# A change to a kernel

A Trainium2 kernel in Tile. Each change is traced through the code before it is run; then its result is given, and at the end why.

## The inputs

From the reference program:

~~~python
kernel_name = 'mk_seq_postln_d1_jaxref_r4_a0e41a'
_drawn_inputs = setup_inputs
def setup_inputs(seed: int=0):
    np.random.seed(seed)
    _w = jnp.asarray
    def _L0_attn_setup():
        import jax, jax.numpy as jnp
        import numpy as np
        D_MODEL, D_STATE, D_CONV, EXPAND = (256, 16, 4, 2)
        D_INNER = EXPAND * D_MODEL
        BATCH, SEQ = (2, 1024)
        key = jax.random.key(seed)
        ks = jax.random.split(key, 6)
        s = 0.02
        return {'input_tensor': jax.random.normal(ks[0], (BATCH, SEQ, D_MODEL), jnp.float32), 'W_in': jax.random.normal(ks[1], (D_MODEL, 2 * D_INNER), jnp.float32) * s, 'conv_w': jax.random.normal(ks[2], (D_INNER, 1, D_CONV), jnp.float32) * s, 'conv_b': jnp.zeros((D_INNER,), jnp.float32), 'W_x': jax.random.normal(ks[3], (D_INNER, 2 * D_STATE + 1), jnp.float32) * s, 'A_log': jnp.log(jnp.arange(1, D_STATE + 1, dtype=jnp.float32)), 'D_param': jnp.ones((D_INNER,), jnp.float32), 'W_out': jax.random.normal(ks[4], (D_INNER, D_MODEL), jnp.float32) * s}
    _L0_attn_in = _L0_attn_setup()
    def _L0_ffn_setup():
        import jax, jax.numpy as jnp
        import numpy as np
        D_MODEL, D_FF, N_EXP = (256, 1024, 8)
        key = jax.random.key(seed)
        ks = jax.random.split(key, 8)
        s = lambda fan_in: 1.0 / np.sqrt(fan_in)
        x = jax.random.normal(ks[0], (4, 512, D_MODEL), dtype=jnp.float32)
        Wr = jax.random.uniform(ks[1], (N_EXP, D_MODEL), jnp.float32, -s(D_MODEL), s(D_MODEL))
        br = jax.random.uniform(ks[2], (N_EXP,), jnp.float32, -s(D_MODEL), s(D_MODEL))
        W1 = jax.random.uniform(ks[3], (N_EXP, D_FF, D_MODEL), jnp.float32, -s(D_MODEL), s(D_MODEL))
        b1 = jax.random.uniform(ks[4], (N_EXP, D_FF), jnp.float32, -s(D_MODEL), s(D_MODEL))
        W2 = jax.random.uniform(ks[5], (N_EXP, D_MODEL, D_FF), jnp.float32, -s(D_FF), s(D_FF))
        b2 = jax.random.uniform(ks[6], (N_EXP, D_MODEL), jnp.float32, -s(D_FF), s(D_FF))
        return {'x': x, 'Wr': Wr, 'br': br, 'W1': W1, 'b1': b1, 'W2': W2, 'b2': b2}
    _L0_ffn_in = _L0_ffn_setup()
    _d = {'L0_attn_input_tensor': _L0_attn_in['input_tensor'], 'L0_attn_W_in': _L0_attn_in['W_in'], 'L0_attn_conv_w': _L0_attn_in['conv_w'], 'L0_attn_conv_b': _L0_attn_in['conv_b'], 'L0_attn_W_x': _L0_attn_in['W_x'], 'L0_attn_A_log': _L0_attn_in['A_log'], 'L0_attn_D_param': _L0_attn_in['D_param'], 'L0_attn_W_out': _L0_attn_in['W_out'], 'L0_ffn_Wr': _L0_ffn_in['Wr'], 'L0_ffn_br': _L0_ffn_in['br'], 'L0_ffn_W1': _L0_ffn_in['W1'], 'L0_ffn_b1': _L0_ffn_in['b1'], 'L0_ffn_W2': _L0_ffn_in['W2'], 'L0_ffn_b2': _L0_ffn_in['b2']}
    _x0 = _d['L0_attn_input_tensor']
    _d['L0_attn_input_tensor'] = jax.random.normal(jax.random.fold_in(jax.random.key(seed), 1), (1, 4096, 256), dtype=_x0.dtype)
    del _x0
    return _d
def setup_inputs(seed=0):
    import zlib
    import numpy as np
    out = dict(_drawn_inputs(seed))
    spreads = {'L0_attn_conv_b': (0.0, 0.354), 'L0_attn_D_param': (1.0, 0.6)}
    factors = {'L0_attn_W_in': 3.15,
     'L0_attn_conv_w': 8.0,
     'L0_attn_W_x': 8.0,
     'L0_attn_A_log': 8.0,
     'L0_attn_W_out': 2.937,
     'L0_ffn_b1': 4.035,
     'L0_ffn_b2': 3.17}
    for name, (base, spread) in spreads.items():
        noise = np.random.default_rng([zlib.crc32(name.encode()), seed]).standard_normal(out[name].shape)
        drawn = base * np.exp(spread * noise) if base else spread * noise
        out[name] = jnp.asarray(drawn.astype(out[name].dtype))
    for name, factor in factors.items():
        out[name] = (out[name] * factor).astype(out[name].dtype)
    return out
~~~

## The kernel

This version passes the check below.

~~~python
from contextlib import ExitStack
import concourse.bass as bass
import concourse.tile as tile
from concourse import mybir
from concourse._compat import with_exitstack
from concourse.masks import make_identity
F32 = mybir.dt.float32
I32 = mybir.dt.int32
BF16 = mybir.dt.bfloat16
AF = mybir.ActivationFunctionType
ALU = mybir.AluOpType
AX = mybir.AxisListType
PSUM = bass.MemoryType.PSUM
DRAM = bass.MemoryType.DRAM
P = 128
T, D = 4096, 256
DI, NS, KC = 512, 16, 4
NE, FF = 8, 1024
TB = 512
NB = T // TB
JT = TB // P
NT = T // P
DC = D // P
CC = DI // P
FC = FF // P
NSB = (T + NE * (P - 1)) // P
EARLY = {n: -(-(n * TB - NE * (P - 1)) // P) for n in (4, 6)}
AHEAD = 2
EPS = 1e-5
XW = 2 * NS + 1
O2 = DC * FF
OB = O2 + FC * D
OC = OB + FC
WROW = OC + D
RD, RB, RC = 0, 32, 64
NR = RC + NS
LOG_TERMS = 7
@with_exitstack
def mamba_moe(
    ctx: ExitStack,
    tc: tile.TileContext,
    x: bass.AP,
    xT: bass.AP,
    W_in: bass.AP,
    conv_w: bass.AP,
    conv_b: bass.AP,
    W_x: bass.AP,
    A_log: bass.AP,
    D_param: bass.AP,
    W_out: bass.AP,
    WrT: bass.AP,
    br: bass.AP,
    experts: bass.AP,
    out: bass.AP,
):
    nc = tc.nc
    const = ctx.enter_context(tc.tile_pool(name="const", bufs=1))
    dram = ctx.enter_context(tc.tile_pool(name="dram", bufs=1, space=DRAM))
    ps = ctx.enter_context(tc.tile_pool(name="ps", bufs=3, space=PSUM))
    def bank(tag, name, bufs=None):
        return ps.tile([P, 512], F32, tag=tag, name=name, bufs=bufs)
    x1d = dram.tile([T, D], F32, name="x1d")
    x1e = {n: dram.tile([n * TB, D], F32, name=f"x1e{n}") for n in EARLY}
    lists = dram.tile([NE * T, 1], F32, name="lists")
    win = const.tile([P, DC, 2 * DI], F32, name="win")
    for dc in range(DC):
        nc.sync.dma_start(win[:, dc, :], W_in[dc * P : (dc + 1) * P, :])
    cw = const.tile([P, CC, KC], F32, name="cw")
    nc.scalar.dma_start(cw, conv_w.rearrange("(c p) k -> p c k", p=P))
    cb = const.tile([P, CC], F32, name="cb")
    nc.scalar.dma_start(cb, conv_b)
    dp = const.tile([P, CC], F32, name="dp")
    nc.scalar.dma_start(dp, D_param)
    wx = const.tile([P, CC, XW], F32, name="wx")
    nc.scalar.dma_start(wx, W_x.rearrange("(c p) n -> p c n", p=P))
    al = const.tile([NS, 1], F32, name="al")
    nc.scalar.dma_start(al, A_log)
    wout = const.tile([P, CC, D], F32, name="wout")
    nc.scalar.dma_start(wout, W_out.rearrange("(c p) d -> p c d", p=P))
    wr = const.tile([P, DC, NE], F32, name="wr")
    nc.scalar.dma_start(wr, WrT.rearrange("(c p) e -> p c e", p=P))
    brb = const.tile([P, NE], F32, name="brb")
    nc.scalar.dma_start(brb, br.to_broadcast([P, NE]))
    ident = const.tile([P, P], F32, name="ident")
    make_identity(nc, ident)
    ones = const.tile([P, P], F32, name="ones")
    nc.gpsimd.memset(ones, 1.0)
    nega = const.tile([NS, 1], F32, name="nega")
    nc.scalar.activation(nega, al, AF.Exp)
    nc.vector.tensor_scalar(nega, nega, -1.0, None, ALU.mult)
    def iota(shape, pattern, base, channel, name):
        t = const.tile(shape, F32, name=name)
        nc.gpsimd.iota(
            t, pattern=pattern, base=base, channel_multiplier=channel,
            allow_small_or_imprecise_dtypes=True,
        )
        return t
    back = iota([P, NE], [[-1, NE]], NE, 0, "back")
    region = iota([P, NE], [[T, NE]], 0, 0, "region")
    part = iota([P, 1], [[0, 1]], 0, 1, "part")
    tok = iota([P, NT], [[P, NT]], 0, 1, "tok")
    first = iota([P, 1], [[0, 1]], 0, P, "first")
    free = const.tile([P, NE * T // P], F32, name="free")
    nc.gpsimd.memset(free, float(T))
    nc.scalar.dma_start(lists.rearrange("(p k) one -> p (k one)", p=P), free)
    tri = const.tile([P, P], F32, name="tri")
    nc.gpsimd.affine_select(
        tri, ones, pattern=[[1, P]], compare_op=ALU.is_gt, fill=0.0, base=0,
        channel_multiplier=-1,
    )
    trib = const.tile([P, P], BF16, name="trib")
    nc.vector.tensor_copy(trib, tri)
    oneb = const.tile([P, P], BF16, name="oneb")
    nc.vector.tensor_copy(oneb, ones)
    ones8 = const.tile([P, NE], F32, name="ones8")
    nc.gpsimd.memset(ones8, 1.0)
    earlier = const.tile([P, NT + 1, NE], BF16, name="earlier")
    nc.gpsimd.memset(earlier, 0.0)
    def layernorm(pool, rows, n, done, name):
        mv = pool.tile([P, n, 2], F32, tag="mv", name=f"mv{name}")
        for j in range(n):
            st = pool.tile([P, 6], F32, tag="st", name=f"st{name}_{j}")
            nc.vector.bn_stats(st, rows[:, j, :])
            nc.vector.bn_aggr(mv[:, j, :], st)
        sd = pool.tile([P, n], F32, tag="sd", name=f"sd{name}")
        nc.vector.tensor_scalar(sd, mv[:, :, 1], EPS, None, ALU.add)
        nc.scalar.activation(sd, sd, AF.Sqrt)
        nc.vector.reciprocal(sd, sd)
        for j in range(n):
            nc.vector.tensor_scalar(
                done[:, j, :], rows[:, j, :], mv[:, j, 0:1], sd[:, j : j + 1],
                ALU.subtract, ALU.mult,
            )
    index = {}
    taken = const.tile([P, NE], F32, name="taken")
    nc.gpsimd.memset(taken, 0.0)
    r1 = ctx.enter_context(tc.tile_pool(name="r1", bufs=1))
    def table(b0, nb, columns, source, final):
        def small(tag, shape, dtype=F32):
            return r1.tile([P, *shape], dtype, tag=tag, name=f"{tag}{b0}")
        widx = const.tile([P, nb], I32, name=f"widx{b0}")
        gidx = const.tile([P, nb], I32, name=f"gidx{b0}")
        sidx = const.tile([P, nb], I32, name=f"sidx{b0}")
        for b in range(nb):
            index[b0 + b] = source, *(t[:, b : b + 1] for t in (widx, gidx, sidx))
        pn = bank("tr", f"pn{b0}", 2)
        nc.tensor.matmul(
            pn[:, 0:NE], lhsT=oneb, rhs=earlier[:, columns, :], start=True, stop=True
        )
        up = small("up", [NE], I32)
        nc.vector.tensor_scalar(
            up, pn[:, 0:NE], float(P - 1) if final else 0.0, None, ALU.add
        )
        nc.vector.tensor_scalar(up, up, -P, None, ALU.bitwise_and)
        whole = small("whole", [NE])
        nc.vector.tensor_tensor(whole, up, taken, ALU.subtract)
        ends = small("ends", [NE])
        nc.vector.tensor_tensor_scan(ends, ones8, whole, 0.0, ALU.mult, ALU.add)
        starts = small("starts", [NE])
        nc.vector.tensor_tensor(starts, ends, whole, ALU.subtract)
        shift = small("shift", [NE])
        nc.vector.tensor_tensor(shift, region, starts, ALU.subtract)
        nc.vector.tensor_tensor(shift, shift, taken, ALU.add)
        full = ends[:, NE - 1 : NE]
        at = small("at", [1])
        nc.vector.scalar_tensor_tensor(at, full, -float(P), first, ALU.add, ALU.min)
        past = small("past", [NE])
        nc.vector.tensor_scalar(past, ends, at, None, ALU.is_le)
        here = small("here", [NE])
        nc.vector.scalar_tensor_tensor(here, starts, at, past, ALU.is_le, ALU.subtract)
        nc.vector.tensor_tensor(here, here, shift, ALU.mult)
        row = small("row", [1])
        nc.vector.tensor_reduce(row, here, AX.X, ALU.add)
        nc.vector.tensor_scalar(row, row, at, 1.0 / P, ALU.add, ALU.mult)
        rowi = small("rowi", [1], I32)
        nc.vector.tensor_copy(rowi, row)
        ids = small("ids", [P])
        nc.gpsimd.indirect_dma_start(
            out=ids[0:nb, :], out_offset=None,
            in_=lists.rearrange("(r p) one -> r (p one)", p=P),
            in_offset=bass.IndirectOffsetOnAxis(ap=rowi[0:nb, :], axis=0),
        )
        eb = small("eb", [1])
        nc.vector.tensor_reduce(eb, past, AX.X, ALU.add)
        ebw = small("ebw", [P])
        nc.vector.tensor_copy(ebw, eb.to_broadcast([P, P]))
        pe = bank("tr", f"pb{b0}", 2)
        nc.tensor.transpose(pe[:, 0:P], ebw, ident)
        wrow = small("wrow", [nb])
        nc.vector.tensor_scalar(wrow, pe[:, 0:nb], float(P), part, ALU.mult, ALU.add)
        nc.vector.tensor_copy(widx, wrow)
        if final:
            over = small("over", [1])
            nc.vector.tensor_scalar(over, first, full, float(T), ALU.is_ge, ALU.mult)
            nc.vector.tensor_scalar(ids[0:nb, :], ids[0:nb, :], over[0:nb, :], None, ALU.max)
        else:
            left = small("left", [NE])
            nc.vector.tensor_scalar(left, starts, -1.0, float(nb * P), ALU.mult, ALU.add)
            nc.vector.scalar_tensor_tensor(left, left, 0.0, whole, ALU.max, ALU.min)
            nc.vector.tensor_tensor(taken, taken, left, ALU.add)
        pi = bank("tr", f"pi{b0}", 2)
        nc.tensor.transpose(pi[:, 0:nb], ids[0:nb, :], ident[0:nb, 0:nb])
        nc.vector.tensor_copy(sidx, pi[:, 0:nb])
        idc = small("idc", [nb])
        nc.vector.tensor_scalar(idc, pi[:, 0:nb], float(T - 1), None, ALU.min)
        nc.vector.tensor_copy(gidx, idc)
    m2 = ctx.enter_context(tc.tile_pool(name="m2", bufs=2))
    m3 = ctx.enter_context(tc.tile_pool(name="m3", bufs=3))
    def fetch(b):
        xg = m3.tile([P, D], F32, tag="xg", name=f"xg{b}", bufs=4)
        nc.gpsimd.indirect_dma_start(
            out=xg, out_offset=None, in_=index[b][0],
            in_offset=bass.IndirectOffsetOnAxis(ap=index[b][2], axis=0),
        )
        we = m3.tile([P, WROW], F32, tag="we", name=f"we{b}")
        nc.gpsimd.indirect_dma_start(
            out=we, out_offset=None, in_=experts,
            in_offset=bass.IndirectOffsetOnAxis(ap=index[b][1], axis=0),
        )
        return xg, we
    def hidden(b, xg, we):
        px = bank("tr", f"pg{b}", 2)
        for dc in range(DC):
            nc.tensor.transpose(
                px[:, dc * P : (dc + 1) * P], xg[:, dc * P : (dc + 1) * P], ident
            )
        xgT = m2.tile([P, DC * P], F32, tag="xgT", name=f"xgT{b}")
        nc.vector.tensor_copy(xgT, px[:, 0 : DC * P])
        hT = m2.tile([P, FC, P], F32, tag="hT", name=f"hT{b}")
        for half in range(2):
            ph = bank("mm", f"ph{b}_{half}")
            fcs = range(half * FC // 2, (half + 1) * FC // 2)
            for n, fc in enumerate(fcs):
                for dc in range(DC):
                    at = dc * FF + fc * P
                    nc.tensor.matmul(
                        ph[:, n * P : (n + 1) * P], lhsT=we[:, at : at + P],
                        rhs=xgT[:, dc * P : (dc + 1) * P],
                        start=(dc == 0), stop=(dc == DC - 1),
                    )
            for n, fc in enumerate(fcs):
                bias = we[:, OB + fc : OB + fc + 1]
                if half == 0:
                    nc.scalar.activation(hT[:, fc, :], ph[:, n * P : (n + 1) * P], AF.Relu, bias=bias)
                else:
                    nc.vector.tensor_scalar(
                        hT[:, fc, :], ph[:, n * P : (n + 1) * P], bias, 0.0, ALU.add, ALU.max
                    )
        return hT
    def close(b, xg, we, hT):
        xs = m2.tile([P, D], F32, tag="xs", name=f"xs{b}")
        nc.vector.tensor_tensor(xs, xg, we[:, OC : OC + D], ALU.add)
        py = bank("o", f"pe{b}")
        for fc in range(FC):
            at = O2 + fc * D
            nc.tensor.matmul(
                py[:, 0:D], lhsT=hT[:, fc, :], rhs=we[:, at : at + D],
                start=(fc == 0), stop=(fc == FC - 1),
            )
        r = m2.tile([P, 1, D], F32, tag="r", name=f"r{b}")
        nc.vector.tensor_tensor(r[:, 0, :], py[:, 0:D], xs, ALU.add)
        y = m3.tile([P, 1, D], F32, tag="y", name=f"y{b}")
        layernorm(m2, r, 1, y, f"m{b}")
        nc.gpsimd.indirect_dma_start(
            out=out, out_offset=bass.IndirectOffsetOnAxis(ap=index[b][3], axis=0),
            in_=y[:, 0, :], in_offset=None, bounds_check=T - 1, oob_is_err=False,
        )
    fetched, hid = {}, {}
    def prefetch(b):
        for ahead in range(b, min(b + AHEAD, NSB - 1) + 1):
            if ahead in index and ahead not in fetched:
                fetched[ahead] = fetch(ahead)
    def step(b):
        prefetch(b)
        if b < NSB:
            hid[b] = hidden(b, *fetched[b])
        if b >= 1:
            close(b - 1, *fetched[b - 1], hid.pop(b - 1))
    with tc.tile_pool(name="a2", bufs=2) as a2, tc.tile_pool(name="a3", bufs=3) as a3:
        def project(i, before):
            xTb = a2.tile([P, DC, TB], F32, tag="xTb", name=f"xTb{i}")
            nc.sync.dma_start(
                xTb, xT[:, i * TB : (i + 1) * TB].rearrange("(c p) t -> p c t", p=P)
            )
            xc = a2.tile([P, CC, KC - 1 + TB], F32, tag="xc", name=f"xc{i}")
            cv = a3.tile([P, CC, TB], F32, tag="cv", name=f"cv{i}")
            sg = a3.tile([P, CC, TB], F32, tag="sg", name=f"sg{i}")
            if before is None:
                nc.gpsimd.memset(xc[:, :, 0 : KC - 1], 0.0)
            else:
                nc.gpsimd.tensor_copy(xc[:, :, 0 : KC - 1], before[:, :, TB : TB + KC - 1])
            for c in range(2 * CC):
                pm = bank("mm", f"pm{i}_{c}")
                for dc in range(DC):
                    nc.tensor.matmul(
                        pm, lhsT=win[:, dc, c * P : (c + 1) * P], rhs=xTb[:, dc, :],
                        start=(dc == 0), stop=(dc == DC - 1),
                    )
                if c >= CC:
                    nc.scalar.activation(sg[:, c - CC, :], pm, AF.Silu)
                    continue
                nc.scalar.copy(xc[:, c, KC - 1 :], pm)
                acc = a3.tile([P, TB], F32, tag="acc", name=f"acc{i}_{c}")
                nc.vector.tensor_scalar(
                    acc, xc[:, c, KC - 1 :], cw[:, c, KC - 1 : KC], cb[:, c : c + 1],
                    ALU.mult, ALU.add,
                )
                for k in range(KC - 1):
                    nc.vector.scalar_tensor_tensor(
                        acc, xc[:, c, k : k + TB], cw[:, c, k : k + 1], acc, ALU.mult, ALU.add
                    )
                nc.scalar.activation(cv[:, c, :], acc, AF.Silu)
            return xc, cv, sg
        def scan(i, cv, hbefore):
            xb = a2.tile([P, JT, D], F32, tag="xb", name=f"xb{i}")
            nc.sync.dma_start(
                xb, x[i * TB : (i + 1) * TB, :].rearrange("(j p) d -> p j d", p=P)
            )
            px = bank("tr", f"px{i}", 2)
            pxv = px[:, 0 : JT * XW].rearrange("p (j n) -> p j n", n=XW)
            for j in range(JT):
                for c in range(CC):
                    nc.tensor.matmul(
                        pxv[:, j, :], lhsT=cv[:, c, j * P : (j + 1) * P], rhs=wx[:, c, :],
                        start=(c == 0), stop=(c == CC - 1),
                    )
            xd = a2.tile([P, JT, XW], F32, tag="xd", name=f"xd{i}")
            nc.scalar.copy(xd, pxv)
            x0 = a2.tile([P, JT], F32, tag="x0", name=f"x0{i}")
            nc.vector.tensor_copy(x0, xd[:, :, 0])
            e = a2.tile([P, JT], F32, tag="e", name=f"e{i}")
            nc.vector.scalar_tensor_tensor(e, x0, -1.0, x0, ALU.mult, ALU.min)
            nc.scalar.activation(e, e, AF.Exp)
            s = a2.tile([P, JT], F32, tag="s", name=f"s{i}")
            nc.vector.tensor_scalar(s, e, 2.0, None, ALU.add)
            nc.vector.reciprocal(s, s)
            nc.vector.tensor_tensor(s, s, e, ALU.mult)
            w = a2.tile([P, JT], F32, tag="w", name=f"w{i}")
            nc.vector.tensor_tensor(w, s, s, ALU.mult)
            q = a2.tile([P, JT], F32, tag="q", name=f"q{i}")
            nc.vector.tensor_scalar(q, w, 1.0 / (2 * LOG_TERMS + 1), None, ALU.mult)
            for k in range(LOG_TERMS - 1, 0, -1):
                nc.vector.scalar_tensor_tensor(q, q, 1.0 / (2 * k + 1), w, ALU.add, ALU.mult)
            nc.vector.scalar_tensor_tensor(q, q, 1.0, s, ALU.add, ALU.mult)
            nc.vector.tensor_scalar(x0, x0, 0.0, None, ALU.max)
            delta = a2.tile([P, JT], F32, tag="delta", name=f"delta{i}")
            nc.vector.scalar_tensor_tensor(delta, q, 2.0, x0, ALU.mult, ALU.add)
            sr = a2.tile([P, JT, NR], F32, tag="sr", name=f"sr{i}")
            nc.gpsimd.memset(sr, 0.0)
            dwide = delta.unsqueeze(2).to_broadcast([P, JT, NS])
            nc.vector.tensor_copy(sr[:, :, RD : RD + NS], dwide)
            nc.vector.tensor_tensor(sr[:, :, RB : RB + NS], xd[:, :, 1 : 1 + NS], dwide, ALU.mult)
            nc.vector.tensor_copy(sr[:, :, RC : RC + NS], xd[:, :, 1 + NS : XW])
            pt = bank("tr", f"pt{i}", 2)
            for j in range(JT):
                nc.tensor.transpose(pt[0:NR, j * P : (j + 1) * P], sr[:, j, :], ident)
            dA = a2.tile([NS, TB], F32, tag="dA", name=f"dA{i}", bufs=1)
            nc.scalar.activation(dA, pt[RD : RD + NS, :], AF.Exp, scale=nega)
            dBx = a2.tile([NS, TB], F32, tag="dBx", name=f"dBx{i}", bufs=1)
            nc.vector.tensor_tensor(dBx, pt[RB : RB + NS, :], cv[0:NS, 0, :], ALU.mult)
            h = a2.tile([NS, TB], F32, tag="h", name=f"h{i}")
            nc.vector.tensor_tensor_scan(
                h, dA, dBx, 0.0 if hbefore is None else hbefore[:, TB - 1 : TB],
                ALU.mult, ALU.add,
            )
            hC = a2.tile([NS, TB], F32, tag="hC", name=f"hC{i}")
            nc.vector.tensor_tensor(hC, pt[RC : RC + NS, :], h, ALU.mult)
            return xb, h, hC
        def finish(i, xb, cv, sg, hC):
            py = bank("o", f"py{i}")
            nc.tensor.matmul(py, lhsT=ones[0:NS, :], rhs=hC, start=True, stop=True)
            for c in range(CC):
                nc.vector.scalar_tensor_tensor(
                    cv[:, c, :], cv[:, c, :], dp[:, c : c + 1], py, ALU.mult, ALU.add
                )
                eng = nc.vector if c % 2 else nc.gpsimd
                eng.tensor_tensor(sg[:, c, :], cv[:, c, :], sg[:, c, :], ALU.mult)
            for jj in range(0, JT, 2):
                po = bank("o", f"po{i}_{jj}")
                for j in (jj, jj + 1):
                    for c in range(CC):
                        nc.tensor.matmul(
                            po[:, (j - jj) * D : (j - jj + 1) * D],
                            lhsT=sg[:, c, j * P : (j + 1) * P], rhs=wout[:, c, :],
                            start=(c == 0), stop=(c == CC - 1),
                        )
                nc.vector.tensor_tensor(
                    xb[:, jj : jj + 2, :], po.rearrange("p (j d) -> p j d", d=D),
                    xb[:, jj : jj + 2, :], ALU.add,
                )
            x1 = a2.tile([P, JT, D], F32, tag="x1", name=f"x1{i}")
            layernorm(a2, xb, JT, x1, f"a{i}")
            for to in (x1d, *(x1e[n] for n in EARLY if i < n)):
                nc.sync.dma_start(
                    to[i * TB : (i + 1) * TB, :].rearrange("(j p) d -> p j d", p=P), x1
                )
            return x1
        def choose(i, x1):
            x1T = a2.tile([P, DC, TB], F32, tag="x1T", name=f"x1T{i}", bufs=1)
            for dc in range(DC):
                px = bank("tr", f"pxT{i}_{dc}", 2)
                for j in range(JT):
                    nc.tensor.transpose(
                        px[:, j * P : (j + 1) * P], x1[:, j, dc * P : (dc + 1) * P], ident
                    )
                nc.scalar.copy(x1T[:, dc, :], px)
            pl = bank("tr", f"pl{i}", 2)
            plv = pl[:, 0 : JT * NE].rearrange("p (j e) -> p j e", e=NE)
            for j in range(JT):
                for dc in range(DC):
                    nc.tensor.matmul(
                        plv[:, j, :], lhsT=x1T[:, dc, j * P : (j + 1) * P], rhs=wr[:, dc, :],
                        start=(dc == 0), stop=(dc == DC - 1),
                    )
            lg = a2.tile([P, JT, NE], F32, tag="lg", name=f"lg{i}")
            nc.vector.tensor_tensor(
                lg, plv, brb.unsqueeze(1).to_broadcast([P, JT, NE]), ALU.add
            )
            return lg
        def place(i, lg):
            best = a2.tile([P, JT], F32, tag="best", name=f"best{i}")
            nc.vector.tensor_reduce(best, lg, AX.X, ALU.max)
            nc.vector.tensor_tensor(
                lg, lg, best.unsqueeze(2).to_broadcast([P, JT, NE]), ALU.is_equal
            )
            backw = back.unsqueeze(1).to_broadcast([P, JT, NE])
            nc.vector.tensor_tensor(lg, lg, backw, ALU.mult)
            nc.vector.tensor_reduce(best, lg, AX.X, ALU.max)
            oh = a2.tile([P, JT, NE], BF16, tag="oh", name=f"oh{i}")
            nc.vector.tensor_tensor(
                oh, backw, best.unsqueeze(2).to_broadcast([P, JT, NE]), ALU.is_equal
            )
            for j in range(JT):
                at = i * JT + j
                nc.vector.tensor_tensor(
                    earlier[:, at + 1, :], earlier[:, at, :], oh[:, j, :], ALU.add
                )
            pr = bank("tr", f"pr{i}", 2)
            prv = pr[:, 0 : JT * NE]
            nc.tensor.matmul(
                prv, lhsT=trib, rhs=oh.rearrange("p j e -> p (j e)"), start=True, stop=False
            )
            nc.tensor.matmul(
                prv, lhsT=oneb,
                rhs=earlier[:, i * JT : (i + 1) * JT, :].rearrange("p j e -> p (j e)"),
                start=False, stop=True,
            )
            rk = a2.tile([P, JT, NE], F32, tag="rk", name=f"rk{i}")
            nc.vector.tensor_tensor(
                rk, prv.rearrange("p (j e) -> p j e", e=NE),
                region.unsqueeze(1).to_broadcast([P, JT, NE]), ALU.add,
            )
            nc.vector.tensor_tensor(rk, rk, oh, ALU.mult)
            nc.vector.tensor_reduce(best, rk, AX.X, ALU.add)
            at = a2.tile([P, JT], I32, tag="at", name=f"at{i}")
            nc.vector.tensor_copy(at, best)
            for j in range(JT):
                put = nc.gpsimd.indirect_dma_start(
                    out=lists,
                    out_offset=bass.IndirectOffsetOnAxis(ap=at[:, j : j + 1], axis=0),
                    in_=tok[:, i * JT + j : i * JT + j + 1], in_offset=None,
                )
                tc.declare_no_dep(put.ins, group="puts", reason="places are distinct")
                tc.add_to_no_dep_group("puts", put.ins)
        made, scanned = {}, {}
        def project_(i):
            made[i] = project(i, made[i - 1][0] if i else None)
        def scan_(i):
            scanned[i] = scan(i, made[i][1], scanned[i - 1][1] if i else None)
        def finish_(i):
            _, cv, sg = made[i]
            xb, _, hC = scanned[i]
            return finish(i, xb, cv, sg, hC)
        def place_(i, x1):
            place(i, choose(i, x1))
            done = len(index)
            if i + 1 in EARLY:
                table(done, EARLY[i + 1] - done, (i + 1) * JT, x1e[i + 1], final=False)
                if not done:
                    prefetch(0)
            if i == NB - 1:
                table(done, NSB - done, NT, x1d, final=True)
        for i in range(NB):
            project_(i)
            if i >= 1:
                scan_(i - 1)
            if i >= 2:
                place_(i - 2, finish_(i - 2))
        step(0)
        scan_(NB - 1)
        step(1)
        x1 = finish_(NB - 2)
        step(2)
        place_(NB - 2, x1)
        step(3)
        x1 = finish_(NB - 1)
        step(4)
        place_(NB - 1, x1)
    for b in range(5, NSB + 1):
        step(b)
def kernel(**inputs):
    import concourse.bacc as bacc
    import numpy as np
    from concourse.bass_utils import run_bass_kernel_spmd
    def given(name):
        return np.asarray(inputs[name])
    x = given("L0_attn_input_tensor").reshape(T, D)
    w1 = given("L0_ffn_W1").reshape(NE, FF, DC, P).transpose(0, 3, 2, 1).reshape(NE * P, DC * FF)
    w2 = given("L0_ffn_W2").reshape(NE, D, FC, P).transpose(0, 3, 2, 1).reshape(NE * P, FC * D)
    b1 = given("L0_ffn_b1").reshape(NE, FC, P).transpose(0, 2, 1).reshape(NE * P, FC)
    b2 = np.broadcast_to(given("L0_ffn_b2")[:, None, :], (NE, P, D)).reshape(NE * P, D)
    arrays = {
        "x": x,
        "xT": x.T,
        "W_in": given("L0_attn_W_in"),
        "conv_w": given("L0_attn_conv_w").reshape(DI, KC),
        "conv_b": given("L0_attn_conv_b").reshape(CC, P).T,
        "W_x": given("L0_attn_W_x"),
        "A_log": given("L0_attn_A_log").reshape(NS, 1),
        "D_param": given("L0_attn_D_param").reshape(CC, P).T,
        "W_out": given("L0_attn_W_out"),
        "WrT": given("L0_ffn_Wr").T,
        "br": given("L0_ffn_br").reshape(1, NE),
        "experts": np.concatenate([w1, w2, b1, b2], axis=1),
    }
    arrays = {f"in_{k}": np.ascontiguousarray(v) for k, v in arrays.items()}
    nc = bacc.Bacc("TRN2", target_bir_lowering=False, num_devices=1)
    args = [
        nc.dram_tensor(k, v.shape, mybir.dt.from_np(v.dtype), kind="ExternalInput").ap()
        for k, v in arrays.items()
    ]
    args.append(nc.dram_tensor("out_0", (T, D), F32, kind="ExternalOutput").ap())
    with tile.TileContext(nc) as tc:
        mamba_moe(tc, *args)
    r = run_bass_kernel_spmd(nc, [arrays], core_ids=[0])
    return r.results[0]["out_0"].reshape(1, T, D)
~~~

## The check

Each version is built for the chip and then run in the instruction-level simulator with its race detector on. The run must end, and the outputs must be finite and agree with the reference within bounds. A version can fail by a data race, a semaphore race, a deadlock, NaN or inf, wrong values, a read of memory that it has not written, or a refusal by the build. The simulator fills memory that was never written with NaN and refuses most reads of bytes that still belong to an earlier tile. Tile gives a tile its slot at its first write; tiles of one tag take their slots in the order in which the code first writes them, while other ready work may be reordered; a deadlock over slots is found when the kernel is built.

## Change 1, to the kernel above

~~~diff
--- before.py
+++ after.py
@@ -7,6 +7,7 @@
 F32 = mybir.dt.float32
 I32 = mybir.dt.int32
 BF16 = mybir.dt.bfloat16
+F16 = mybir.dt.float16
 AF = mybir.ActivationFunctionType
 ALU = mybir.AluOpType
 AX = mybir.AxisListType
@@ -27,6 +28,7 @@
 EARLY = {n: -(-(n * TB - NE * (P - 1)) // P) for n in (4, 6)}
 AHEAD = 2
 EPS = 1e-5
+OFF = 2 * NE * T
 XW = 2 * NS + 1
 O2 = DC * FF
 OB = O2 + FC * D
@@ -59,9 +61,7 @@
     ps = ctx.enter_context(tc.tile_pool(name="ps", bufs=3, space=PSUM))
     def bank(tag, name, bufs=None):
         return ps.tile([P, 512], F32, tag=tag, name=name, bufs=bufs)
-    x1d = dram.tile([T, D], F32, name="x1d")
-    x1e = {n: dram.tile([n * TB, D], F32, name=f"x1e{n}") for n in EARLY}
-    lists = dram.tile([NE * T, 1], F32, name="lists")
+    x1d = dram.tile([T + 1, D], F32, name="x1d")
     win = const.tile([P, DC, 2 * DI], F32, name="win")
     for dc in range(DC):
         nc.sync.dma_start(win[:, dc, :], W_in[dc * P : (dc + 1) * P, :])
@@ -98,11 +98,23 @@
     back = iota([P, NE], [[-1, NE]], NE, 0, "back")
     region = iota([P, NE], [[T, NE]], 0, 0, "region")
     part = iota([P, 1], [[0, 1]], 0, 1, "part")
-    tok = iota([P, NT], [[P, NT]], 0, 1, "tok")
-    first = iota([P, 1], [[0, 1]], 0, P, "first")
-    free = const.tile([P, NE * T // P], F32, name="free")
-    nc.gpsimd.memset(free, float(T))
-    nc.scalar.dma_start(lists.rearrange("(p k) one -> p (k one)", p=P), free)
+    LH = NE * T // P // P
+    lrow = iota([P, LH * P], [[P, LH * P]], 0, 0, "lrow")
+    lcol = iota([P, P], [[1, P]], 0, 0, "lcol")
+    prow = iota([P, LH], [[P * P, LH]], 0, P, "prow")
+    blockno = iota([P, NSB], [[P, NSB]], 0, 0, "blockno")
+    blockoff = iota([P, NSB], [[P, NSB]], OFF, 0, "blockoff")
+    code = const.tile([P, NT], F32, name="code")
+    for base, at in ((1, 0), (-T // 2, NT // 2)):
+        nc.gpsimd.iota(
+            code[:, at : at + NT // 2], pattern=[[P, NT // 2]], base=base, channel_multiplier=1,
+            allow_small_or_imprecise_dtypes=True,
+        )
+    lists = const.tile([P, LH * P], F32, name="lists")
+    nc.gpsimd.memset(lists, 0.0)
+    zero = const.tile([1, D], F32, name="zero")
+    nc.gpsimd.memset(zero, 0.0)
+    nc.scalar.dma_start(x1d[T : T + 1, :], zero)
     tri = const.tile([P, P], F32, name="tri")
     nc.gpsimd.affine_select(
         tri, ones, pattern=[[1, P]], compare_op=ALU.is_gt, fill=0.0, base=0,
@@ -135,21 +147,18 @@
     taken = const.tile([P, NE], F32, name="taken")
     nc.gpsimd.memset(taken, 0.0)
     r1 = ctx.enter_context(tc.tile_pool(name="r1", bufs=1))
-    def table(b0, nb, columns, source, final):
+    def table(b0, nb, columns, early):
         def small(tag, shape, dtype=F32):
             return r1.tile([P, *shape], dtype, tag=tag, name=f"{tag}{b0}")
-        widx = const.tile([P, nb], I32, name=f"widx{b0}")
-        gidx = const.tile([P, nb], I32, name=f"gidx{b0}")
-        sidx = const.tile([P, nb], I32, name=f"sidx{b0}")
-        for b in range(nb):
-            index[b0 + b] = source, *(t[:, b : b + 1] for t in (widx, gidx, sidx))
+        def wide(a):
+            return a.unsqueeze(1).to_broadcast([P, nb, NE])
         pn = bank("tr", f"pn{b0}", 2)
         nc.tensor.matmul(
             pn[:, 0:NE], lhsT=oneb, rhs=earlier[:, columns, :], start=True, stop=True
         )
         up = small("up", [NE], I32)
         nc.vector.tensor_scalar(
-            up, pn[:, 0:NE], float(P - 1) if final else 0.0, None, ALU.add
+            up, pn[:, 0:NE], 0.0 if early else float(P - 1), None, ALU.add
         )
         nc.vector.tensor_scalar(up, up, -P, None, ALU.bitwise_and)
         whole = small("whole", [NE])
@@ -159,59 +168,55 @@
         starts = small("starts", [NE])
         nc.vector.tensor_tensor(starts, ends, whole, ALU.subtract)
         shift = small("shift", [NE])
-        nc.vector.tensor_tensor(shift, region, starts, ALU.subtract)
+        nc.vector.scalar_tensor_tensor(shift, region, -float(OFF), starts, ALU.add, ALU.subtract)
         nc.vector.tensor_tensor(shift, shift, taken, ALU.add)
-        full = ends[:, NE - 1 : NE]
-        at = small("at", [1])
-        nc.vector.scalar_tensor_tensor(at, full, -float(P), first, ALU.add, ALU.min)
-        past = small("past", [NE])
-        nc.vector.tensor_scalar(past, ends, at, None, ALU.is_le)
-        here = small("here", [NE])
-        nc.vector.scalar_tensor_tensor(here, starts, at, past, ALU.is_le, ALU.subtract)
-        nc.vector.tensor_tensor(here, here, shift, ALU.mult)
-        row = small("row", [1])
+        number = blockno[:, 0:nb].unsqueeze(2).to_broadcast([P, nb, NE])
+        past = small("past", [nb, NE])
+        nc.vector.tensor_tensor(past, wide(ends), number, ALU.is_le)
+        here = small("here", [nb, NE])
+        nc.vector.tensor_tensor(here, wide(starts), number, ALU.is_le)
+        nc.vector.tensor_tensor(here, here, past, ALU.subtract)
+        nc.vector.tensor_tensor(here, here, wide(shift), ALU.mult)
+        row = small("row", [nb])
         nc.vector.tensor_reduce(row, here, AX.X, ALU.add)
-        nc.vector.tensor_scalar(row, row, at, 1.0 / P, ALU.add, ALU.mult)
-        rowi = small("rowi", [1], I32)
-        nc.vector.tensor_copy(rowi, row)
-        ids = small("ids", [P])
-        nc.gpsimd.indirect_dma_start(
-            out=ids[0:nb, :], out_offset=None,
-            in_=lists.rearrange("(r p) one -> r (p one)", p=P),
-            in_offset=bass.IndirectOffsetOnAxis(ap=rowi[0:nb, :], axis=0),
-        )
-        eb = small("eb", [1])
+        nc.vector.tensor_tensor(row, row, blockoff[:, 0:nb], ALU.add)
+        pick = small("pick", [LH, nb])
+        for h in range(LH):
+            nc.vector.tensor_scalar(pick[:, h, :], row, prow[:, h : h + 1], None, ALU.is_equal)
+        pi = bank("tr", f"pi{b0}", 2)
+        for h in range(LH):
+            nc.tensor.matmul(
+                pi[:, 0:nb], lhsT=lists[:, h * P : (h + 1) * P], rhs=pick[:, h, :],
+                start=(h == 0), stop=(h == LH - 1),
+            )
+        eb = small("eb", [nb])
         nc.vector.tensor_reduce(eb, past, AX.X, ALU.add)
-        ebw = small("ebw", [P])
-        nc.vector.tensor_copy(ebw, eb.to_broadcast([P, P]))
-        pe = bank("tr", f"pb{b0}", 2)
-        nc.tensor.transpose(pe[:, 0:P], ebw, ident)
-        wrow = small("wrow", [nb])
-        nc.vector.tensor_scalar(wrow, pe[:, 0:nb], float(P), part, ALU.mult, ALU.add)
-        nc.vector.tensor_copy(widx, wrow)
-        if final:
-            over = small("over", [1])
-            nc.vector.tensor_scalar(over, first, full, float(T), ALU.is_ge, ALU.mult)
-            nc.vector.tensor_scalar(ids[0:nb, :], ids[0:nb, :], over[0:nb, :], None, ALU.max)
-        else:
+        nc.vector.tensor_scalar(eb, eb, float(NE - 1), float(P), ALU.min, ALU.mult)
+        widx = const.tile([P, nb], I32, name=f"widx{b0}")
+        nc.vector.tensor_scalar(widx, eb, part, None, ALU.add)
+        half = small("half", [nb])
+        nc.vector.tensor_scalar(half, pi[:, 0:nb], 0.0, -float(T + 1), ALU.is_gt, ALU.mult)
+        tidx = const.tile([P, nb], I32, name=f"tidx{b0}")
+        nc.vector.scalar_tensor_tensor(tidx, pi[:, 0:nb], float(T), half, ALU.add, ALU.add)
+        for b in range(nb):
+            index[b0 + b] = early, widx[:, b : b + 1], tidx[:, b : b + 1]
+        if early:
             left = small("left", [NE])
             nc.vector.tensor_scalar(left, starts, -1.0, float(nb * P), ALU.mult, ALU.add)
             nc.vector.scalar_tensor_tensor(left, left, 0.0, whole, ALU.max, ALU.min)
             nc.vector.tensor_tensor(taken, taken, left, ALU.add)
-        pi = bank("tr", f"pi{b0}", 2)
-        nc.tensor.transpose(pi[:, 0:nb], ids[0:nb, :], ident[0:nb, 0:nb])
-        nc.vector.tensor_copy(sidx, pi[:, 0:nb])
-        idc = small("idc", [nb])
-        nc.vector.tensor_scalar(idc, pi[:, 0:nb], float(T - 1), None, ALU.min)
-        nc.vector.tensor_copy(gidx, idc)
     m2 = ctx.enter_context(tc.tile_pool(name="m2", bufs=2))
     m3 = ctx.enter_context(tc.tile_pool(name="m3", bufs=3))
     def fetch(b):
         xg = m3.tile([P, D], F32, tag="xg", name=f"xg{b}", bufs=4)
-        nc.gpsimd.indirect_dma_start(
-            out=xg, out_offset=None, in_=index[b][0],
+        rows = nc.gpsimd.indirect_dma_start(
+            out=xg, out_offset=None, in_=x1d,
             in_offset=bass.IndirectOffsetOnAxis(ap=index[b][2], axis=0),
         )
+        early = index[b][0]
+        if early:
+            tc.declare_no_dep(rows.ins, group=f"after{early}", reason="later rows")
+            tc.add_to_no_dep_group(f"rows{early}", rows.ins)
         we = m3.tile([P, WROW], F32, tag="we", name=f"we{b}")
         nc.gpsimd.indirect_dma_start(
             out=we, out_offset=None, in_=experts,
@@ -262,7 +267,7 @@
         y = m3.tile([P, 1, D], F32, tag="y", name=f"y{b}")
         layernorm(m2, r, 1, y, f"m{b}")
         nc.gpsimd.indirect_dma_start(
-            out=out, out_offset=bass.IndirectOffsetOnAxis(ap=index[b][3], axis=0),
+            out=out, out_offset=bass.IndirectOffsetOnAxis(ap=index[b][2], axis=0),
             in_=y[:, 0, :], in_offset=None, bounds_check=T - 1, oob_is_err=False,
         )
     fetched, hid = {}, {}
@@ -390,10 +395,13 @@
                 )
             x1 = a2.tile([P, JT, D], F32, tag="x1", name=f"x1{i}")
             layernorm(a2, xb, JT, x1, f"a{i}")
-            for to in (x1d, *(x1e[n] for n in EARLY if i < n)):
-                nc.sync.dma_start(
-                    to[i * TB : (i + 1) * TB, :].rearrange("(j p) d -> p j d", p=P), x1
-                )
+            put = nc.sync.dma_start(
+                x1d[i * TB : (i + 1) * TB, :].rearrange("(j p) d -> p j d", p=P), x1
+            )
+            for n in EARLY:
+                if i >= n:
+                    tc.declare_no_dep(put.ins, group=f"rows{n}", reason="later rows")
+                    tc.add_to_no_dep_group(f"after{n}", put.ins)
             return x1
         def choose(i, x1):
             x1T = a2.tile([P, DC, TB], F32, tag="x1T", name=f"x1T{i}", bufs=1)
@@ -454,14 +462,30 @@
             nc.vector.tensor_reduce(best, rk, AX.X, ALU.add)
             at = a2.tile([P, JT], I32, tag="at", name=f"at{i}")
             nc.vector.tensor_copy(at, best)
+            coli = a2.tile([P, JT], I32, tag="coli", name=f"coli{i}")
+            nc.vector.tensor_scalar(coli, at, P - 1, None, ALU.bitwise_and)
+            row = a2.tile([P, JT], F32, tag="row", name=f"row{i}")
+            nc.vector.tensor_tensor(row, best, coli, ALU.subtract)
+            col = a2.tile([P, JT], F32, tag="col", name=f"col{i}")
+            nc.vector.tensor_copy(col, coli)
+            rowh = a2.tile([P, JT, LH * P], F16, tag="rowh", name=f"rowh{i}")
+            colh = a2.tile([P, JT, P], F16, tag="colh", name=f"colh{i}")
             for j in range(JT):
-                put = nc.gpsimd.indirect_dma_start(
-                    out=lists,
-                    out_offset=bass.IndirectOffsetOnAxis(ap=at[:, j : j + 1], axis=0),
-                    in_=tok[:, i * JT + j : i * JT + j + 1], in_offset=None,
+                nc.gpsimd.tensor_scalar(
+                    rowh[:, j, :], lrow, row[:, j : j + 1],
+                    code[:, i * JT + j : i * JT + j + 1], ALU.is_equal, ALU.mult,
                 )
-                tc.declare_no_dep(put.ins, group="puts", reason="places are distinct")
-                tc.add_to_no_dep_group("puts", put.ins)
+                nc.vector.tensor_scalar(
+                    colh[:, j, :], lcol, col[:, j : j + 1], None, ALU.is_equal
+                )
+            pz = bank("tr", f"pz{i}", 2)
+            for h in range(LH):
+                for j in range(JT):
+                    nc.tensor.matmul(
+                        pz[:, h * P : (h + 1) * P], lhsT=rowh[:, j, h * P : (h + 1) * P],
+                        rhs=colh[:, j, :], start=(j == 0), stop=(j == JT - 1),
+                    )
+            nc.vector.tensor_tensor(lists, lists, pz[:, 0 : LH * P], ALU.add)
         made, scanned = {}, {}
         def project_(i):
             made[i] = project(i, made[i - 1][0] if i else None)
@@ -475,17 +499,17 @@
             place(i, choose(i, x1))
             done = len(index)
             if i + 1 in EARLY:
-                table(done, EARLY[i + 1] - done, (i + 1) * JT, x1e[i + 1], final=False)
-                if not done:
-                    prefetch(0)
-            if i == NB - 1:
-                table(done, NSB - done, NT, x1d, final=True)
+                table(done, EARLY[i + 1] - done, (i + 1) * JT, early=i + 1)
+            elif i == NB - 1:
+                table(done, NSB - done, NT, early=None)
         for i in range(NB):
             project_(i)
             if i >= 1:
                 scan_(i - 1)
             if i >= 2:
                 place_(i - 2, finish_(i - 2))
+            if 0 in index:
+                prefetch(0)
         step(0)
         scan_(NB - 1)
         step(1)
@@ -495,8 +519,9 @@
         step(3)
         x1 = finish_(NB - 1)
         step(4)
+        step(5)
         place_(NB - 1, x1)
-    for b in range(5, NSB + 1):
+    for b in range(6, NSB + 1):
         step(b)
 def kernel(**inputs):
     import concourse.bacc as bacc
~~~

### Trace

1. Hunks in order.
- Adds `F16` and `OFF = 2*NE*T` = 65536.
- DRAM: `x1d` grows to [4097, 256]. `x1e` and DRAM `lists` go.
- Const: `tok`, `first`, `free` go. `lrow`, `lcol`, `prow`, `blockno`, `blockoff`, `code`, SBUF `lists` [128, 256] and `zero` [1, 256] come in.
- `table`: the list gather becomes `pick` plus two fp32 matmuls into `pi`. `past`, `here`, `row` widen to `nb` columns, and `tidx` replaces `gidx`/`sidx`.
- `fetch`: every block gathers from `x1d`, with no-dep groups `rows4/6` and `after4/6`.
- `close`: scatter index becomes `index[b][2]`.
- `finish`: one put to `x1d`, with groups.
- `place`: scatter to DRAM becomes one-hot `rowh`, `colh` (fp16, pool `a2`), bank `pz`, and an add into `lists`.
- Driver: `prefetch(0)` moves after `place_`, and `step(5)` precedes the last `place_`.

2. Constants. NSB = 5112//128 = 39. EARLY[4] = 9, EARLY[6] = 17. The tables have 9, 8 and 22 blocks. LH = 32768/128/128 = 2.

3. Is the code exact in fp16? Columns 0..15 of `code` give 1..2048. For columns 16..31 the base is `-T // 2` = -2048, so the range is -2048..-1. All are integers of magnitude at most 2048, exact in fp16. Decode: token 0 has code 1, and 1 + 4096 - 4097 = 0. Token 2047 has 2048, giving 2047. Token 2048 has -2048, giving 2048. Token 4095 has -1, giving 4095. Empty 0 gives 4096, the zero row.

4. Does `pz` address the list properly? `lhsT=rowh[:, j, h*P:...]` puts list row on the output partition, and `colh` puts the column on the free axis. `row = best - coli` is a multiple of 128 and `lrow` holds 0, 128 .. 32640. A token contributes to one cell only, and others add zero. Group h=1 starts in the same bank after h=0 has ended. Its `start=True` clears bits, not data, so half 0 survives for the add.

5. Does the lookup match? When `here` is 1, row = region - 65536 - starts + taken + 128b + 65536. `prow[r,h]` = 16384h + 128r, the same scale. In the final table a block past the end has row 128b + 65536, which no `prow` reaches (maximum 32640), so `pi` = 0 and `tidx` = 4096. The gather reads row 4096, which `x1d[T : T + 1, :]` from `zero` fills. The scatter has `bounds_check=T - 1` and drops it. `eb` of 8 is clamped to 7. Values close.

6. Are the early counts covered? For 2048 tokens the floors sum to a multiple of 128 that is at least 1032, hence at least 1152 = 9 blocks. For 3072 tokens at least 2056, hence 17 blocks. `left` then updates `taken` as before. No early block is short.

7. Ordering on `x1d`. A gather with `early` = 4 is exempted from puts i >= 4 only; puts 0..3 stay ordered. Its indices come from `lists` at that time, all below 2048. With `early` = 6, puts 4 and 5 are not in `after6`, so they stay ordered, and indices are below 3072. Final gathers carry no exemption. Exempted pairs touch distinct rows. How the builder treats two declarations on one put is not in the printed lines.

8. Operands. `gpsimd.tensor_scalar` reads `lrow`, `row`, `code`, all SBUF fp32, both pointer scalars fp32. `coli` uses `bitwise_and` int to int. `tidx` has one PSUM input. Pool touches no PSUM. Banks: tr 2, mm 3, o 3 = 8.

9. Slots at `step(5)`. Its prefetch writes `we7`, which takes the slot of `we4`; `close(4)` in the same step frees it, using nothing from `place_(7)`. No cycle appears.

10. Does SBUF still fit? `rowh` is 4·256·2 = 2048 B with two buffers, `colh` 4·128·2 = 1024 B with two, together 6144 B more. The total, per partition:
- const: win 8192, wout 4096, wx 528, cw/cb/dp/al/wr/brb 196, ident+ones 1024, nega/back/region/part 72, lrow 1024, lcol 512, prow 8, blockno+blockoff 312, code 128, lists 1024, zero 1024 (one partition, but reserved on all), tri 512, trib+oneb 512, ones8 32, earlier 528, taken 32, index tiles 312. About 20068.
- r1: five [NE] tiles 160, past 704, here 704, row 88, pick 176, eb 88, half 88, left 32. 2040.
- m2 ×2: 1024 + 4096 + 1024 + 1024 + 36 = 7204, so 14408.
- m3: xg 4·1024 = 4096; WROW = 4360, 17440·3 = 52320; y 3072. 59488.
- a3 ×3: cv 8192, sg 8192, acc 2048. 55296.
- a2: xTb 8192, xc 16480, xb 8192, xd 1056, six smalls 192, sr 2560, dA+dBx 4096, h+hC 8192, x1 8192, mv/st/sd 144, x1T 4096, lg 256, best 32, oh 128, rk 256, at 32, coli/row/col 96, rowh 4096, colh 2048. 68336.

11. Sum: 20068 + 2040 + 14408 + 59488 + 55296 + 68336 = 219636 B. The Trainium skill's SBUF page gives 224 KiB active less 16 KiB of DMA-descriptor scratch, about 208 KiB = 212992 B. The excess is 6644 B, without any padding.

12. Cross-check with the passing kernel: const 17348 (with free 1024, tok 128, first 4, three index sets 468), r1 about 1476, a2 62096, others unchanged. Total 210112 B, which fits with 2880 B spare. The growth is 2720 + 564 + 6240 = 9524 B, more than three times the spare. Can the pools avoid living together? `const`, `r1`, `m2`, `m3` are entered on `ctx`, and `a2`, `a3` open inside them, so all six coexist. No tile was shrunk and no `bufs` lowered to pay for `rowh` and `colh`.

13. Weighing. The arithmetic, the codes, the zero row and the exemptions trace as sound. The space total exceeds the usable partition, which would stop allocation at build time on every schedule, before any run. The remaining doubt is the exact usable size. The forecast is a refusal by the build for lack of SBUF.

Verdict before the run: the build refuses it (chance of passing: 19 in 100).

### Result

The version was refused by the build.

~~~text
ValueError: Not enough space for pool "a3" with 54 kb per partition, max_allocated=0 in MemoryType.SB. There was 46.5 kb per partition left
  Pool allocated at kernel.py:284
  line 559, in kernel: mamba_moe(tc, *args)
~~~

## Trying a fix

Steps 10 to 12 found this fault: pool "a3" needs 54 kb and 46.5 kb is left, 7.5 kb short. A repair must free that much. `zero`, `rowh` and `colh` give 4 kb back, and a single buffer for `x1`, whose tiles never overlap in code order, gives 4 kb.

~~~diff
--- before.py
+++ after.py
@@ -113,7 +113,5 @@
     lists = const.tile([P, LH * P], F32, name="lists")
     nc.gpsimd.memset(lists, 0.0)
-    zero = const.tile([1, D], F32, name="zero")
-    nc.gpsimd.memset(zero, 0.0)
-    nc.scalar.dma_start(x1d[T : T + 1, :], zero)
+    nc.scalar.dma_start(x1d[T : T + 1, :], lists[0:1, 0:D])
     tri = const.tile([P, P], F32, name="tri")
     nc.gpsimd.affine_select(
@@ -394,5 +392,5 @@
                     xb[:, jj : jj + 2, :], ALU.add,
                 )
-            x1 = a2.tile([P, JT, D], F32, tag="x1", name=f"x1{i}")
+            x1 = a2.tile([P, JT, D], F32, tag="x1", name=f"x1{i}", bufs=1)
             layernorm(a2, xb, JT, x1, f"a{i}")
             put = nc.sync.dma_start(
@@ -469,6 +467,6 @@
             col = a2.tile([P, JT], F32, tag="col", name=f"col{i}")
             nc.vector.tensor_copy(col, coli)
-            rowh = a2.tile([P, JT, LH * P], F16, tag="rowh", name=f"rowh{i}")
-            colh = a2.tile([P, JT, P], F16, tag="colh", name=f"colh{i}")
+            rowh = a2.tile([P, JT, LH * P], F16, tag="rowh", name=f"rowh{i}", bufs=1)
+            colh = a2.tile([P, JT, P], F16, tag="colh", name=f"colh{i}", bufs=1)
             for j in range(JT):
                 nc.gpsimd.tensor_scalar(
~~~

The patch frees 1024 + 4096 + 2048 + 1024 = 8192 B against about 7680 B missing, so some 512 B remain. Each `x1`, `rowh` and `colh` has its last use before the next is written, and `lists` is zero when its row is copied. The remaining risk is a second fault that the refusal hid, above all the two no-dep declarations on one put. Chance of passing: 77 in 100.

The patched version passed the check.

The run confirms that the pools fit together and that the build accepts both declarations on one put; it says nothing of a chip, where it was not run. The patch cures the fault for the check. It gives up the second buffers of `x1`, `rowh` and `colh`, and the first add into `lists` now waits for the zero row's DMA. `xTb`, used only in `project`, could yield 4096 B too. No hunk was tested alone.

## Why change 1 failed

The deciding rule is that pools open at the same time must fit in one partition together. The Trainium skill's SBUF page gives about 208 KiB usable, and the message gives what was left for the last pool. The change did not enlarge that pool. Before it, the same `a3` lines were protected by a smaller total, about 210112 B before padding.

On a chip. The build refuses this version, so no program exists and nothing reaches a chip.

The trace in hindsight. Steps 11 and 12 decided it, and both hold: the total exceeds the usable partition, and all six pools are open together.

The trace's excess is 6644 B and the message implies about 7680 B. The roughly 1036 B between them comes mostly from the padding that step 11 left out. The message does not print the exact usable size.

Step 7's open point, how the builder treats two no-dep declarations on one put, could not show in the first run, which stopped at pool allocation. The patched version keeps those declarations and passes, so they are accepted. No second fault showed.

To carry over. When a change adds tiles in SBUF, enlarges them or gives them more buffers, add up every pool open at the same time, in bytes and times `bufs`, against the usable partition. The pool named in a space error may be merely the last one opened, not the one that grew.
